# A change to a kernel

A Trainium2 kernel in raw Bass. Each change is traced through the code before it is run; then its result is given, and at the end why.

## The inputs

From the reference program:

~~~python
kernel_name = 'mk_prb_d1_jaxref_r4_e9b5a7'
_drawn_inputs = setup_inputs
def setup_inputs(seed: int=0):
    np.random.seed(seed)
    _w = jnp.asarray
    def _L0_attn_setup():
        import jax, jax.numpy as jnp
        import numpy as np
        D_MODEL = 256
        N_HEAD = 16
        SEQ = 512
        BATCH = 2
        key = jax.random.key(seed)
        x = jax.random.normal(key, (BATCH, SEQ, D_MODEL), dtype=jnp.float32)
        return {'x': x}
    _L0_attn_in = _L0_attn_setup()
    def _L0_ffn_setup():
        import jax, jax.numpy as jnp
        import numpy as np
        LORA_DIM = 16
        LORA_TOKEN_INDEX = 1
        B, S, D, H = (4, 512, 256, 1024)
        key = jax.random.key(seed)
        ks = jax.random.split(key, 6)
        x = jax.random.normal(ks[0], (B, S, D), dtype=jnp.float32)
        W1 = jax.random.normal(ks[1], (H, D), dtype=jnp.float32) * 0.02
        b1 = jnp.zeros((H,), dtype=jnp.float32)
        W2 = jax.random.normal(ks[2], (D, H), dtype=jnp.float32) * 0.02
        b2 = jnp.zeros((D,), dtype=jnp.float32)
        scale = jnp.asarray(0.001, dtype=jnp.float32)
        return {'x': x, 'W1': W1, 'b1': b1, 'W2': W2, 'b2': b2, 'scale': scale}
    _L0_ffn_in = _L0_ffn_setup()
    _d = {'L0_attn_x': _L0_attn_in['x'], 'L0_ffn_W1': _L0_ffn_in['W1'], 'L0_ffn_b1': _L0_ffn_in['b1'], 'L0_ffn_W2': _L0_ffn_in['W2'], 'L0_ffn_b2': _L0_ffn_in['b2'], 'L0_ffn_scale': _L0_ffn_in['scale']}
    _x0 = _d['L0_attn_x']
    _d['L0_attn_x'] = jax.random.normal(jax.random.fold_in(jax.random.key(seed), 1), (8, 1024, 256), dtype=_x0.dtype)
    del _x0
    return _d
def setup_inputs(seed=0):
    import zlib
    import numpy as np
    out = dict(_drawn_inputs(seed))
    spreads = {'L0_ffn_b1': (0.0, 0.313), 'L0_ffn_b2': (0.0, 0.1)}
    factors = {}
    for name, (base, spread) in spreads.items():
        noise = np.random.default_rng([zlib.crc32(name.encode()), seed]).standard_normal(out[name].shape)
        drawn = base * np.exp(spread * noise) if base else spread * noise
        out[name] = jnp.asarray(drawn.astype(out[name].dtype))
    for name, factor in factors.items():
        out[name] = (out[name] * factor).astype(out[name].dtype)
    return out
~~~

## The kernel

This version passes the check below. Parts that the changes do not touch are left out, as marked.

~~~python
from contextlib import ExitStack
import concourse.bass as bass
from concourse import mybir
FP32 = mybir.dt.float32
FP32R = mybir.dt.float32r
FP16 = mybir.dt.float16
I32 = mybir.dt.int32
ALU = mybir.AluOpType
ACT = mybir.ActivationFunctionType
B, S, D, HID = 8, 1024, 256, 1024
P = 128
HEADS, HD = 16, 16
NT = S // P
DT = D // P
MT = HID // P
BANK = 512
GH = 4
GROUPS = HEADS // GH
VW = 32
QSCALE = 1024.0
EXP_SCALE = HD ** -0.5 / QSCALE ** 2
EPS = 1e-5
CHUNK = 512
TB = CHUNK // P
NLORA = 4
HEAD_ROWS = 4 * HD
SLOTS = [
# ... lines 28 to 37 left out
NS = len(SLOTS)
HALF_DONE = (3, NS - 1)
SEQ = NS * GROUPS
ALL = B * SEQ
RING = 3
assert all(sum(n for _, _, n in segs) == BANK for segs in SLOTS)
assert sum(n for segs in SLOTS for _, _, n in segs) == sum(S - P * kb for kb in range(NT))
def columns(i):
    at = 0
    for kb, q0, n in SLOTS[i]:
        yield kb, q0, n, at, q0 == kb * P
        at += n
DIAG = [sum(c[4] for c in columns(i)) for i in range(NS)]
def masks_before(slot):
    return 2 * (slot // NS * sum(DIAG) + sum(DIAG[:slot % NS]))
PAIRS = SEQ // 2
BETWEEN = {
# ... lines 55 to 57 left out
BEHIND = {
    0: [("ffn1", 0, 0, 1)],
    1: [("ffn1", 0, 1, MT)],
    2: [("ffn2", 0, 0, 6, 12)],
    3: [("ffn2", 0, 0, 12, 18)],
    4: [("ffn2", 0, 0, 18, 24)],
    5: [("ffn2", 0, 1, 0, 6)],
    6: [("ffn2", 0, 1, 6, 11), ("xn", 0)],
    7: [("ffn2", 0, 1, 11, 16), ("xn", 1)],
    8: [("ffn2", 0, 1, 16, 20), ("xn", 2)],
    9: [("ffn2", 0, 1, 20, 24), ("xn", 3)],
    10: [("ffn1", 1, 0, MT)],
    11: [("ffn2", 1, 0, 6, 12)],
    12: [("ffn2", 1, 0, 12, 18)],
    13: [("ffn2", 1, 0, 18, 24)],
    14: [("ffn2", 1, 1, 0, 6)],
    15: [("ffn2", 1, 1, 6, 12)],
    16: [("ffn2", 1, 1, 12, 18)],
    17: [("ffn2", 1, 1, 18, 24)],
}
FIRST_BETWEEN = {**BETWEEN, 2: [], 3: [("ffn2", 0, 0, 0, 6)]}
FIRST_BEHIND = {
    **BEHIND,
    0: [],
    1: [],
    2: [("ffn1", 0, 0, MT)],
    3: [("ffn2", 0, 0, 6, 12)],
    4: [("ffn2", 0, 0, 12, 18)],
    5: [("ffn2", 0, 0, 18, 24)],
    6: [("ffn2", 0, 1, 0, 6), ("xn", 0)],
    7: [("ffn2", 0, 1, 6, 12), ("xn", 1)],
    8: [("ffn2", 0, 1, 12, 18), ("xn", 2)],
    9: [("ffn2", 0, 1, 18, 24), ("xn", 3)],
}
def bursts(b):
    return (1, 10) if b else (2, 10)
FFN2_PASSES = 3 * MT
LN_STATS, LN_RSTD, LN_APPLY, ADD_B2 = 2, 3, (3, 4), (5, 7)
SCALE_ODD, ADD_M1, SPLIT_XT, SPLIT_M1, ADD_M2, COPY_V, SPLIT_M2 = 10, 10, 11, 13, 15, 16, (17, 0)
PIECES = 4
XT_USES = 4
EARLY = (4, 2)
GELUS = 4
def early_before(b, c):
    return sum(EARLY) * b + sum(EARLY[:c])
def work_of(table, b, p):
    for what, *arg in table.get(p, ()):
        if what != "xn" or b + 1 < B:
            yield what, b + (what == "xn"), *arg
def between(b, p):
    return work_of(BETWEEN if b else FIRST_BETWEEN, b, p)
def behind(b, p):
    return work_of(BEHIND if b else FIRST_BEHIND, b, p)
def heads_of(g):
    return slice(2 * GH * (g // 2) + g % 2, 2 * GH * (g // 2 + 1), 2)
def _uses():
    pieces = [("xn", 0, u) for u in range(XT_USES)]
    for b in range(B):
        for p in range(PAIRS):
            for what, of, *key in (*between(b, p), *behind(b, p)):
                if what == "ffn1":
                    pieces += [(what, of, key[0], m) for m in range(*key[1:])]
                elif what == "xn" or key[3] == FFN2_PASSES:
                    pieces.append((what, of, *key[:2]))
    bank, had, end = {}, [0, 0], {}
    for piece in pieces:
        what, b, *key = piece
        at = sum(key) % 2 if what == "ffn1" else key[1] if what == "ffn2" else key[0] % 2 if b == 0 else 0
        bank[piece] = at, had[at]
        had[at] += 1
        end[piece] = len(end)
    return {piece: (*bank[piece], end[piece]) for piece in bank}
USE = _uses()
assert len(USE) == XT_USES * B + B * (2 * MT + 2 * DT)
STACK_DMAS = 2 + GH
STORE_DMAS = 3
QUARTERS = P // VW
OUT_DMAS = QUARTERS * DT * 2
def attention_ffn(nc, x, w1t, w2t, b1, b2, scale, out):
    ctx = ExitStack()
    with ctx:
        def sb(name, shape, dt=FP32):
            return ctx.enter_context(nc.sbuf_tensor(name, shape, dt))
        def pb(name, shape):
            return ctx.enter_context(nc.psum_tensor(name, shape, FP32))
        def sem(name):
            return ctx.enter_context(nc.semaphore(name))
        k_dram = nc.dram_tensor("k_dram", [B, HEADS, HD, 2, S], FP16, kind="Internal").ap()
        q_dram = nc.dram_tensor("q_dram", [B, HEADS, HD, 2, 2, S], FP16, kind="Internal").ap()
        even_dram = nc.dram_tensor("even_dram", [B, 2 * NLORA, D], FP32, kind="Internal").ap()
        q_stack = sb("q_stack", [P, 2, 2, S], FP16)
        k_stack = sb("k_stack", [P, 2, 2, S], FP16)
        probs = sb("probs", [P, RING, GH, BANK])
        v_ones = sb("v_ones", [P, NT, HEADS, VW])
        xn = sb("xn", [P, NT, D])
        xt_w2 = sb("xt_w2", [P, DT * S])
        xt = xt_w2[:, :].rearrange("p (t s) -> p t s", t=DT)
        w2 = xt_w2[:, :].rearrange("p (t o) -> p t o", t=MT)
        w1 = sb("w1", [P, DT, HID])
        xt_hi = sb("xt_hi", [P, DT, S], FP32R)
        xt_lo = sb("xt_lo", [P, DT, S], FP32R)
        xt_pair = sb("xt_pair", [P, 2, DT, S], FP16)
        w1_hi = sb("w1_hi", [P, DT, HID], FP32R)
        w1_lo = sb("w1_lo", [P, DT, HID], FP32R)
        w2_hi = sb("w2_hi", [P, MT, D], FP32R)
        w2_lo = sb("w2_lo", [P, MT, D], FP32R)
        gelu = sb("gelu", [P, GELUS, CHUNK])
        g_hi = sb("g_hi", [P, MT, CHUNK], FP32R)
        g_lo = sb("g_lo", [P, MT, CHUNK], FP32R)
        even = sb("even", [P, 2 * NLORA, D])
        odd = sb("odd", [P, DT, 2 * NLORA])
        acc = sb("acc", [P, 2, DT, S // VW, VW])
        o_sb = sb("o_sb", [P, BANK])
        rden = sb("rden", [P, BANK // VW, 1])
        o_norm = sb("o_norm", [P, BANK // VW, HD])
        stats = sb("stats", [P, NT, 6])
        mean_var = sb("mean_var", [P, NT, 2])
        var_eps = sb("var_eps", [P, NT, 1])
        rstd = sb("rstd", [P, NT, 1])
        newton = sb("newton", [P, NT, 1])
        ident = sb("ident", [P, P])
        b1_sb = sb("b1_sb", [P, MT])
        b2_sb = sb("b2_sb", [P, DT, VW])
        scale_sb = sb("scale_sb", [P, 1])
        scores = pb("scores", [P, 2, 2 * BANK])
        o_ps = pb("o_ps", [P, 2, BANK])
        work = pb("work", [P, 2, BANK])
        consts_in, b1_in = sem("consts_in"), sem("b1_in")
        ident_zero, ident_made, v_ones_made = sem("ident_zero"), sem("ident_made"), sem("v_ones_made")
        x_in = [sem(f"x_in{i}") for i in range(4)]
        acc_in, w1_in, w2_in = sem("acc_in"), sem("w1_in"), sem("w2_in")
        stacks_in = [sem("stacks_in0"), sem("stacks_in1")]
        even_out, even_in, out_stored = sem("even_out"), sem("even_in"), sem("out_stored")
        xn_half_ready = sem("xn_half_ready")
        pair_out = [sem(f"pair_out{t}") for t in range(DT)]
        scores_ready, exp_done, masked, pv_done = sem("scores_ready"), sem("exp_done"), sem("masked"), sem("pv_done")
        o_evac = [sem("o_evac0"), sem("o_evac1")]
        work_ready = sem("work_ready")
        work_free = [sem("work_free0"), sem("work_free1")]
        g_split, m2_added, gelu_early = sem("g_split"), sem("m2_added"), sem("gelu_early")
        w1_ready, w2_ready = sem("w1_ready"), sem("w2_ready")
        xn_ready, pair_ready, xt_split, v_ready = sem("xn_ready"), sem("pair_ready"), sem("xt_split"), sem("v_ready")
        o_added, ffn_added, w2_half_free = sem("o_added"), sem("ffn_added"), sem("w2_half_free")
        chain = sem("chain")
        block = ctx.enter_context(nc.Block())
        def x_quarter(eng, b, i):
            blocks = slice(NT // 4 * i, NT // 4 * (i + 1))
            eng.dma_start(xn[:, blocks, :], x[b, :, :].rearrange("(t p) d -> p t d", p=P)[:, blocks, :])\
               .then_inc(x_in[i], 16)
        def acc_quarter(eng, b, j):
            eng.dma_start(acc[VW * j:VW * (j + 1), b % 2, :, :, :],
                          x[b, :, :].rearrange("(a r) (t j c) -> j r t a c", r=VW, t=DT, j=QUARTERS)[j]).then_inc(acc_in, 16)
        def q_part(eng, b, t, part):
            heads = slice(HEADS // DT * t, HEADS // DT * (t + 1))
            eng.dma_start(q_dram[b, heads, :, :, part, :].rearrange("h c a s -> (h c) a s"),
                          xt_pair[:, part, t, :].unsqueeze(1).broadcast_to([P, 2, S])).then_inc(pair_out[t], 16)
        def stacks_half(eng, b, g, h):
            rows = slice(HEAD_ROWS * h, HEAD_ROWS * (h + 1))
            eng.dma_start(q_stack[rows, g % 2, :, :],
                          q_dram[b, heads_of(g), :, :, :, :].rearrange("(u h) c a e s -> h (c a e) u s", h=2)[h])\
               .then_inc(stacks_in[g % 2], 16)
            for u in range(GH // 2):
                eng.dma_start(k_stack[rows, g % 2, u, :],
                              k_dram[b, heads_of(g), :, :, :].rearrange("(u h) c a s -> u h (c a) s", h=2)[u, h]
                              .unsqueeze(1).broadcast_to([2 * HD, 2, S])).then_inc(stacks_in[g % 2], 16)
        @block.sync
        def _(sp):
            def load_x(b):
                for i in range(4):
                    x_quarter(sp, b, i)
            def load_acc(b):
                for j in range(QUARTERS):
                    acc_quarter(sp, b, j)
            def store_acc(b, half, t):
                sp.wait_ge(o_added, 2 * (GROUPS * b + 2 * t + 1) + half + 1)
                sp.wait_ge(ffn_added, 2 * DT * b + DT * half + t + 1)
                rows = slice(BANK // VW * half, BANK // VW * (half + 1))
                for j in range(QUARTERS):
                    sp.dma_start(out[b, :, :].rearrange("(a r) (t j c) -> j r t a c", r=VW, t=DT, j=QUARTERS)[j, :, t, rows, :],
                                 acc[VW * j:VW * (j + 1), b % 2, t, rows, :]).then_inc(out_stored, 16)
            def load_w1():
                sp.dma_start(w1[:, :, :], w1t.rearrange("(t p) h -> p t h", p=P)).then_inc(w1_in, 16)
            def load_w2():
                sp.dma_start(w2, w2t.rearrange("(t p) o -> p t o", p=P)).then_inc(w2_in, 16)
            def store_even(b):
                sp.dma_start(even_dram[b, :, :], xn[1:1 + 4 * NLORA:2, 0, :]).then_inc(even_out, 16)
            def load_even(b):
                sp.wait_ge(even_out, 16 * b + 16)
                sp.dma_start(even[:, :, :], even_dram[b, :, :].partition_broadcast(P)).then_inc(even_in, 16)
            def store_k(b, t):
                heads = slice(HEADS // DT * t, HEADS // DT * (t + 1))
                sp.wait_ge(pair_ready, DT * b + t + 1)
                sp.dma_start(k_dram[b, heads, :, :, :].rearrange("h c a s -> (h c) a s"),
                             xt_pair[:, :, t, :]).then_inc(pair_out[t], 16)
            def store_heads(b, t):
                store_k(b, t)
                for part in range(2):
                    q_part(sp, b, t, part)
            def load_stacks(b, g):
                sp.wait_ge(pair_out[g // 2], 16 * STORE_DMAS * (b + 1))
                for h in range(2):
                    stacks_half(sp, b, g, h)
            def scored(slots):
                sp.wait_ge(scores_ready, 2 * slots)
            x_quarter(sp, 0, 0)
            x_quarter(sp, 0, 2)
            load_w1()
            sp.wait_ge(xn_half_ready, 1)
            store_even(0)
# ... lines 267 to 275 left out
            for b in range(B):
# ... lines 277 to 281 left out
                    load_w1()
                if b:
                    store_acc(b - 1, 1, 1)
                scored(SEQ * b + NS)
                load_stacks(b, 2)
                if more:
                    if b:
                        sp.wait_ge(out_stored, 16 * OUT_DMAS * b)
                    load_acc(b + 1)
                    sp.wait_ge(xn_ready, b + 2)
                    store_even(b + 1)
                    sp.wait_ge(m2_added, b + 1)
                    load_even(b + 1)
                store_acc(b, 0, 0)
                scored(SEQ * b + 2 * NS)
                load_stacks(b, 3)
                if more:
                    store_heads(b + 1, 0)
                    store_heads(b + 1, 1)
                    sp.wait_ge(xt_split, b + 2)
                    load_w2()
                    scored(SEQ * b + 3 * NS)
                    load_stacks(b + 1, 0)
                store_acc(b, 1, 0)
                store_acc(b, 0, 1)
                if more:
                    scored(SEQ * (b + 1))
                    load_stacks(b + 1, 1)
            store_acc(B - 1, 1, 1)
            sp.wait_ge(out_stored, 16 * OUT_DMAS * B)
        @block.gpsimd
        def _(pool):
            pool.memset(ident[:, :], 0.0).then_inc(ident_zero, 1)
            pool.memset(v_ones[:, :, :, HD:HD + 1], 1.0)
            pool.memset(v_ones[:, :, :, HD + 1:VW], 0.0).then_inc(v_ones_made, 1)
            pool.wait_ge(ident_zero, 1)
            pool.affine_select(out=ident[:, :], in_=ident[:, :], compare_op=ALU.not_equal, fill=1.0, base=0,
                               pattern=[[-1, P]], channel_multiplier=1).then_inc(ident_made, 1)
            for slot in range(ALL):
                if not DIAG[slot % NS]:
                    continue
                for half in range(2):
                    pool.wait_ge(exp_done, 2 * slot + half + 1)
                    for _, _, _, at, diagonal in columns(slot % NS):
                        if diagonal:
                            blk = probs[:, slot % RING, 2 * half:2 * half + 2, at:at + P]
                            pool.affine_select(out=blk, in_=blk, compare_op=ALU.is_ge, fill=0.0, base=0,
                                               pattern=[[0, 2], [1, P]], channel_multiplier=-1).then_inc(masked, 1)
        @block.scalar
        def _(act):
            def exps(slot):
                for half in range(2):
                    act.wait_ge(scores_ready, 2 * slot + half + 1)
                    act.activation(probs[:, slot % RING, 2 * half:2 * half + 2, :].rearrange("p h q -> p (h q)"),
                                   scores[:, half, :], ACT.Exp, scale=EXP_SCALE).then_inc(exp_done, 1)
            def copy_v(g):
                act.copy(v_ones[:, :, heads_of(g), 0:HD],
                         xn[:, :, :].rearrange("p t (h d) -> p t h d", h=HEADS)[:, :, heads_of(g), :]).then_inc(v_ready, 1)
            def gelus(b, c):
                for m in range(MT):
                    bank, had, end = USE["ffn1", b, c, m]
                    done = MT * (2 * b + c) + m
                    if m < EARLY[c]:
                        act.wait_ge(work_free[bank], had + 1)
                        act.activation(gelu[:, m % GELUS, :], gelu[:, m % GELUS, :], ACT.Gelu,
                                       bias=b1_sb[:, m:m + 1]).then_inc(gelu_early, 1)
                        continue
                    act.wait_ge(work_ready, end + 1)
                    act.wait_ge(g_split, done + 1 - GELUS)
                    act.activation(gelu[:, m % GELUS, :], work[:, bank, :], ACT.Gelu,
                                   bias=b1_sb[:, m:m + 1]).then_inc(work_free[bank], 1)
            x_quarter(act, 0, 1)
            x_quarter(act, 0, 3)
            act.dma_start(scale_sb[:, :], scale.partition_broadcast(P)).then_inc(consts_in, 16)
            act.dma_start(b1_sb[:, :], b1).then_inc(b1_in, 16)
            for j in range(QUARTERS):
                act.dma_start(b2_sb[VW * j:VW * (j + 1), :, :],
                              b2.rearrange("(t j c) -> j t c", t=DT, j=QUARTERS)[j].partition_broadcast(VW))\
                   .then_inc(consts_in, 16)
                acc_quarter(act, 0, j)
            act.wait_ge(xn_ready, 1)
            act.wait_ge(v_ones_made, 1)
            copy_v(0)
            act.wait_ge(pair_ready, 1)
            q_part(act, 0, 0, 1)
            copy_v(1)
            act.wait_ge(pair_out[0], 16 * STORE_DMAS)
            stacks_half(act, 0, 0, 1)
            copy_v(2)
            copy_v(3)
            exps(0)
            exps(1)
            act.wait_ge(b1_in, 16)
            for b in range(B):
                for p in range(PAIRS):
                    slot = SEQ * b + 2 * p
                    for ahead in (slot + 2, slot + 3):
                        if ahead < ALL:
                            exps(ahead)
                    if p in bursts(b):
                        gelus(b, bursts(b).index(p))
        @block.tensor
        def _(pe):
            def bank_for(*piece):
                bank, had, _ = USE[piece]
                if had:
                    pe.wait_ge(work_free[bank], had)
                return bank
            def scores_of(slot):
                b, g, i = slot // SEQ, slot // NS % GROUPS, slot % NS
                if i == 0:
                    pe.wait_ge(stacks_in[g % 2], 16 * STACK_DMAS * (2 * b + g // 2 + 1))
                for half in range(2):
                    if 2 * slot + half >= 2:
                        pe.wait_ge(exp_done, 2 * slot + half - 1)
                    for kb, q0, n, at, _ in columns(i):
                        for h in range(2):
                            rows = slice(HEAD_ROWS * h, HEAD_ROWS * (h + 1))
                            last = pe.matmul(scores[:, half, h * BANK + at:h * BANK + at + n],
                                             k_stack[rows, g % 2, half, kb * P:(kb + 1) * P],
                                             q_stack[rows, g % 2, half, q0:q0 + n], start=at == 0, stop=True,
                                             skip_group_check=True)
                    last.then_inc(scores_ready, 1)
            def times_v(slot):
                b, g, i = slot // SEQ, slot // NS % GROUPS, slot % NS
                if i == 0:
                    pe.wait_ge(v_ready, GROUPS * b + g + 1)
                pe.wait_ge(exp_done, 2 * slot + 2)
                masks = masks_before(slot) + DIAG[i]
                for kb, q0, n, at, diagonal in columns(i):
                    half = q0 // BANK
                    if diagonal:
                        masks += 1
                        pe.wait_ge(masked, masks)
                    if kb == 0 and slot >= NS:
                        pe.wait_ge(o_evac[half], GROUPS * b + g)
                    for j in range(GH):
                        last = pe.matmul(o_ps[VW * j:VW * (j + 1), half, q0 % BANK:q0 % BANK + n],
                                         v_ones[:, kb, heads_of(g).start + 2 * j, :], probs[:, slot % RING, j, at:at + n],
                                         start=kb == 0, stop=True, skip_group_check=True)
                last.then_inc(pv_done, 1)
            def ffn1(b, c, first, until):
                tok = slice(CHUNK * c, CHUNK * (c + 1))
                if c == 0 and first == 0:
                    pe.wait_ge(w1_ready, b + 1)
                    pe.wait_ge(xt_split, b + 1)
                for m in range(first, until):
                    hid = slice(P * m, P * (m + 1))
                    bank = bank_for("ffn1", b, c, m)
                    passes = [(w, xx, t) for t in range(DT) for w, xx in ((w1_hi, xt_hi), (w1_hi, xt_lo), (w1_lo, xt_hi))]
                    for n, (w, xx, t) in enumerate(passes):
                        last = pe.matmul(work[:, bank, :], w[:, t, hid], xx[:, t, tok],
                                         start=n == 0, stop=n == len(passes) - 1)
                    last.then_inc(work_ready, 1)
            def ffn2(b, c, t, first, until):
                if first == 0 and t == 0:
                    pe.wait_ge(w2_ready, 2 * b + 1)
                bank = bank_for("ffn2", b, c, t) if first == 0 else USE["ffn2", b, c, t][0]
                cols = slice(P * t, P * (t + 1))
                passes = [(gg, w, m) for m in range(MT) for gg, w in ((g_hi, w2_hi), (g_lo, w2_hi), (g_hi, w2_lo))]
                for n in range(first, until):
                    gg, w, m = passes[n]
                    if t == 0 and n % 3 == 0:
                        pe.wait_ge(g_split, MT * (2 * b + c) + m + 1)
                    if t == 0 and n == FFN2_PASSES // 2:
                        pe.wait_ge(w2_ready, 2 * b + 2)
                    last = pe.matmul(work[:, bank, :], w[:, m, cols], gg[:, m, :],
                                     start=n == 0, stop=n == FFN2_PASSES - 1)
                    if (c, t, n) == (1, 1, FFN2_PASSES // 2 - 1):
                        last.then_inc(w2_half_free, 1)
                if until == FFN2_PASSES:
                    last.then_inc(work_ready, 1)
            def transpose_xn(b, u):
                if b == 0 and u == 0:
                    pe.wait_ge(xn_half_ready, 1)
                else:
                    pe.wait_ge(xn_ready, b + 1)
                bank = bank_for("xn", b, u)
                for t in range(BANK // P):
                    last = pe.transpose(work[:, bank, P * t:P * (t + 1)],
                                        xn[:, 4 * (u % 2) + t, P * (u // 2):P * (u // 2 + 1)], ident[:, :])
                last.then_inc(work_ready, 1)
            pe.wait_ge(ident_made, 1)
            for u in range(XT_USES):
                transpose_xn(0, u)
            scores_of(0)
            scores_of(1)
            for b in range(B):
                for p in range(PAIRS):
                    slot = SEQ * b + 2 * p
                    if slot + 2 < ALL:
                        scores_of(slot + 2)
                    end = (b, p) == (B - 1, PAIRS - 1)
                    if not end:
                        times_v(slot)
                        times_v(slot + 1)
                    for what, of, *arg in between(b, p):
                        ffn2(of, *arg)
                    if slot + 3 < ALL:
                        scores_of(slot + 3)
                    for what, of, *arg in behind(b, p):
                        if what == "ffn1":
                            ffn1(of, *arg)
                        elif what == "ffn2":
                            ffn2(of, *arg)
                        else:
                            transpose_xn(of, *arg)
                    if end:
                        times_v(slot)
                        times_v(slot + 1)
        @block.vector
        def _(dve):
            links = [0]
            def link(ins):
                links[0] += 1
                ins.then_inc(chain, 1)
                dve.wait_ge(chain, links[0])
            def ln_stats(b):
                for t in range(NT):
                    if t % (NT // 4) == 0:
                        dve.wait_ge(x_in[t // (NT // 4)], 16 * b + 16)
                    ins = dve.bn_stats(stats[:, t, :], xn[:, t, :])
                link(ins)
                for t in range(NT):
                    ins = dve.bn_aggr(mean_var[:, t, :], stats[:, t, :])
                link(ins)
            def ln_rstd():
                link(dve.tensor_scalar(var_eps[:, :, :], mean_var[:, :, 1:2], EPS, None, ALU.add))
                link(dve.tensor_scalar(newton[:, :, :].bitcast(I32), var_eps[:, :, :].bitcast(I32), 1, None,
                                       ALU.logical_shift_right))
                link(dve.tensor_scalar(rstd[:, :, :].bitcast(I32), newton[:, :, :].bitcast(I32), -1.0,
                                       float(0x5F3759DF), ALU.mult, ALU.add))
                for _ in range(3):
                    link(dve.scalar_tensor_tensor(newton[:, :, :], rstd[:, :, :], -0.5, rstd[:, :, :], ALU.mult, ALU.mult))
                    link(dve.tensor_tensor(newton[:, :, :], newton[:, :, :], var_eps[:, :, :], ALU.mult))
                    link(dve.scalar_tensor_tensor(rstd[:, :, :], newton[:, :, :], 1.5, rstd[:, :, :], ALU.add, ALU.mult))
            def ln_apply(half, done):
                for t in range(NT // 2 * half, NT // 2 * (half + 1)):
                    ins = dve.tensor_scalar(xn[:, t, :], xn[:, t, :], mean_var[:, t, 0:1], rstd[:, t, :],
                                            ALU.subtract, ALU.mult)
                if done is not None:
                    ins.then_inc(done, 1)
            def evac_xt(b, u):
                bank, _, end = USE["xn", b, u]
                dve.wait_ge(work_ready, end + 1)
                dve.tensor_copy(xt[:, u // 2, BANK * (u % 2):BANK * (u % 2 + 1)], work[:, bank, :])\
                   .then_inc(work_free[bank], 1)
            def evacuated(*piece):
                bank, had, _ = USE[piece]
                dve.wait_ge(work_free[bank], had + 1)
            def split_pair(b, t):
                evacuated("xn", b, 2 * t)
                evacuated("xn", b, 2 * t + 1)
                dve.wait_ge(pair_out[t], 16 * STORE_DMAS * b)
                link(dve.tensor_scalar(xt_pair[:, 0, t, :], xt[:, t, :], QSCALE, None, ALU.mult))
                dve.scalar_tensor_tensor(xt_pair[:, 1, t, :], xt[:, t, :], QSCALE, xt_pair[:, 0, t, :],
                                         ALU.mult, ALU.subtract).then_inc(pair_ready, 1)
            def split(hi, lo, full, done):
                link(dve.tensor_copy(hi, full))
                dve.tensor_tensor(lo, full, hi.bitcast(FP32), ALU.subtract).then_inc(done, 1)
            def scale_odd():
                rows = xt[:, :, 2:2 + 4 * NLORA:2]
                link(dve.tensor_scalar(odd[:, :, :], rows, scale_sb[:, 0:1], None, ALU.mult))
            def split_pieces(hi, lo, full, done, count=PIECES):
                n = hi.shape[1] // count
                pieces = [slice(n * i, n * (i + 1)) for i in range(count)]
                for cols in pieces:
                    ins = dve.tensor_copy(hi[:, cols], full[:, cols])
                link(ins)
                for cols in pieces:
                    ins = dve.tensor_tensor(lo[:, cols], full[:, cols], hi[:, cols].bitcast(FP32), ALU.subtract)
                ins.then_inc(done, 1)
            def split_xt():
                split_pieces(xt_hi[:, :, :].rearrange("p t s -> p (t s)"), xt_lo[:, :, :].rearrange("p t s -> p (t s)"),
                             xt_w2[:, :], xt_split)
            def copy_v(g):
                dve.tensor_copy(v_ones[:, :, heads_of(g), 0:HD],
                                xn[:, :, :].rearrange("p t (h d) -> p t h d", h=HEADS)[:, :, heads_of(g), :])\
                   .then_inc(v_ready, 1)
            def add_m1(b):
                dve.wait_ge(w1_in, 16 * b + 16)
                dve.wait_ge(even_in, 16 * b + 16)
                for t in range(DT):
                    for i in range(NLORA):
                        part = w1[:, t, D * i:D * (i + 1)]
                        ins = dve.scalar_tensor_tensor(part, even[:, i, :], odd[:, t, i:i + 1], part, ALU.mult, ALU.add)
                link(ins)
            def split_m1():
                split_pieces(w1_hi[:, :, :].rearrange("p t h -> p (t h)"), w1_lo[:, :, :].rearrange("p t h -> p (t h)"),
                             w1[:, :, :].rearrange("p t h -> p (t h)"), w1_ready)
            def add_m2(b):
# ... lines 573 to 576 left out
                for t in range(DT):
                    for i in range(NLORA):
                        part = w2_v[:, :, t, cols * i:cols * (i + 1)]
                        ins = dve.scalar_tensor_tensor(
                            part, even[:, NLORA + i, :].rearrange("p (a c) -> p c a", c=step),
                            odd[:, t, NLORA + i:NLORA + i + 1], part, ALU.mult, ALU.add)
                ins.then_inc(m2_added, 1)
                dve.wait_ge(m2_added, b + 1)
            def split_m2(half):
                rows = slice(MT // 2 * half, MT // 2 * (half + 1))
                split_pieces(w2_hi[:, rows, :].rearrange("p t o -> p (t o)"), w2_lo[:, rows, :].rearrange("p t o -> p (t o)"),
                             w2[:, rows, :].rearrange("p t o -> p (t o)"), w2_ready, PIECES // 2)
            def add_b2(b, t):
                dve.wait_ge(acc_in, 16 * QUARTERS * (b + 1))
                part = acc[:, b % 2, t, :, :]
                link(dve.tensor_tensor(part, part, b2_sb[:, t, :].unsqueeze(1).broadcast_to([P, S // VW, VW]), ALU.add))
            def evac_o(slot):
                b, g, half = slot // SEQ, slot // NS % GROUPS, HALF_DONE.index(slot % NS)
                dve.wait_ge(pv_done, slot + 1)
                dve.transpose(o_sb[:, :], o_ps[:, half, :]).then_inc(o_evac[half], 1)
                dve.wait_ge(o_evac[half], slot // NS + 1)
                o_t = o_sb[:, :].rearrange("p (a c) -> p a c", c=VW)
                link(dve.reciprocal(rden[:, :, :], o_t[:, :, HD:HD + 1]))
                link(dve.tensor_tensor(o_norm[:, :, :], o_t[:, :, 0:HD],
                                       rden[:, :, :].broadcast_to([P, BANK // VW, HD]), ALU.mult))
                part = acc[:, b % 2, g // 2, BANK // VW * half:BANK // VW * (half + 1), HD * (g % 2):HD * (g % 2 + 1)]
                dve.tensor_tensor(part, part, o_norm[:, :, :], ALU.add).then_inc(o_added, 1)
                dve.wait_ge(o_added, 2 * (slot // NS) + half + 1)
            def add_ffn(b, c, t):
                bank, _, end = USE["ffn2", b, c, t]
                dve.wait_ge(work_ready, end + 1)
                dve.transpose(o_sb[:, :], work[:, bank, :]).then_inc(work_free[bank], 1)
                evacuated("ffn2", b, c, t)
                part = acc[:, b % 2, t, CHUNK // VW * c:CHUNK // VW * (c + 1), :]
                dve.tensor_tensor(part, part, o_sb[:, :].rearrange("p (a c) -> p a c", c=VW), ALU.add)\
                   .then_inc(ffn_added, 1)
                dve.wait_ge(ffn_added, 2 * DT * b + DT * c + t + 1)
            def copy_early(b, c, first, until):
                for m in range(first, min(until, EARLY[c])):
                    bank, _, end = USE["ffn1", b, c, m]
                    dve.wait_ge(work_ready, end + 1)
                    dve.tensor_copy(gelu[:, m % GELUS, :], work[:, bank, :]).then_inc(work_free[bank], 1)
            def split_gelu(b, c):
                for m in range(MT):
                    if m < EARLY[c]:
                        dve.wait_ge(gelu_early, early_before(b, c) + m + 1)
                    else:
                        evacuated("ffn1", b, c, m)
                    split(g_hi[:, m, :], g_lo[:, m, :], gelu[:, m % GELUS, :], g_split)
# ... lines 626 to 630 left out
            for t in range(DT):
                for half in range(2):
# ... lines 633 to 635 left out
                    ins = dve.scalar_tensor_tensor(xt_pair[:, 1, t, tok], work[:, half, :], QSCALE,
                                                   xt_pair[:, 0, t, tok], ALU.mult, ALU.subtract)
                ins.then_inc(pair_ready, 1)
                for half in range(2):
                    evac_xt(0, 2 * t + half)
            dve.wait_ge(consts_in, 16 * (1 + QUARTERS))
            for u in range(XT_USES):
                evacuated("xn", 0, u)
# ... lines 644 to 647 left out
            for b in range(B):
                more = b + 1 < B
                for p in range(PAIRS):
                    slot = SEQ * b + 2 * p
                    end = (b, p) == (B - 1, PAIRS - 1)
                    def evac_slots():
                        for s in (slot, slot + 1):
                            if s % NS in HALF_DONE:
                                evac_o(s)
# ... lines 657 to 659 left out
                    if b == 0 and p == 0:
                        add_m2(0)
                    if b == 0 and p == 1:
                        for t in range(DT):
                            add_b2(0, t)
                    if p not in bursts(b) and not end:
                        evac_slots()
                    if p == SPLIT_M2[1] and b or (b, p) == (0, 1):
                        split_m2(1 if b else 0)
                    for what, of, *arg in behind(b, p):
                        if what == "ffn1":
                            copy_early(of, *arg)
                            if arg[2] == MT:
                                split_gelu(of, arg[0])
                        elif what == "ffn2" and arg[3] == FFN2_PASSES:
                            add_ffn(of, *arg[:2])
                        elif what == "xn":
                            evac_xt(of, *arg)
                            if arg[0] == 1:
                                split_pair(of, 0)
                    if b == 0 and p == bursts(b)[0]:
                        split_m2(1)
                    if p in bursts(b) or end:
                        evac_slots()
                    if more:
                        if p == bursts(b)[1]:
                            split_pair(b + 1, 1)
                        if p == LN_STATS:
                            ln_stats(b + 1)
                        if p == LN_RSTD:
                            ln_rstd()
                        if p == LN_APPLY[0]:
                            ln_apply(0, None)
                        if p == LN_APPLY[1]:
                            ln_apply(1, xn_ready)
                        if p in ADD_B2:
                            add_b2(b + 1, ADD_B2.index(p))
                        if p == SCALE_ODD:
                            scale_odd()
                        if p == SPLIT_XT:
                            split_xt()
                        if p == COPY_V:
                            for g in range(GROUPS - 1):
# ... lines 703 to 711 left out
def kernel(**inputs):
# ... lines 713 to 724 left out
    args = [nc.dram_tensor(n, a.shape, mybir.dt.from_np(a.dtype), kind="ExternalInput").ap() for n, a in arrays.items()]
    args.append(nc.dram_tensor("out", (B, S, D), FP32, kind="ExternalOutput").ap())
# ... lines 727 to 730 left out
~~~

## The check

Each version is built for the chip and then run in the instruction-level simulator with its race detector on. The run must end, and the outputs must be finite and agree with the reference within bounds. A version can fail by a data race, a semaphore race, a deadlock, NaN or inf, wrong values, a read of memory that it has not written, or a refusal by the build. The simulator fills memory that was never written with NaN and refuses most reads of bytes that still belong to an earlier tile. The race detector takes semaphore waits and drains, with what follows from them, as order. Queue order serves between TensorE's matmuls and transposes, except in the row-tile case below; on another engine it does not order a compute instruction's write after an earlier compute instruction's read, whatever the distance. It also counts as data races, when nothing orders them, two engines on one PSUM bank and 32-partition quadrant, reads included; two matmuls from different row tiles of one tiling mode into one bank and quadrant; and two Pool instructions in which different Q7 cores both read or both write the same 16 partitions, the cores being counted from each operand's start partition. A wait on an engine's compute instruction covers its earlier compute instructions. Most reads of SBUF or PSUM bytes last written under another tensor's name are refused, padding included.

## Change 1, to the kernel above

~~~diff
--- before.py
+++ after.py
@@ -62,11 +62,11 @@
     3: [("ffn2", 0, 0, 12, 18)],
     4: [("ffn2", 0, 0, 18, 24)],
     5: [("ffn2", 0, 1, 0, 6)],
-    6: [("ffn2", 0, 1, 6, 11), ("xn", 0)],
-    7: [("ffn2", 0, 1, 11, 16), ("xn", 1)],
-    8: [("ffn2", 0, 1, 16, 20), ("xn", 2)],
-    9: [("ffn2", 0, 1, 20, 24), ("xn", 3)],
-    10: [("ffn1", 1, 0, MT)],
+    6: [("ffn2", 0, 1, 6, 12)],
+    7: [("ffn2", 0, 1, 12, 18)],
+    8: [("ffn2", 0, 1, 18, 24)],
+    9: [("ffn1", 1, 0, 1)],
+    10: [("ffn1", 1, 1, MT)],
     11: [("ffn2", 1, 0, 6, 12)],
     12: [("ffn2", 1, 0, 12, 18)],
     13: [("ffn2", 1, 0, 18, 24)],
@@ -84,51 +84,47 @@
     3: [("ffn2", 0, 0, 6, 12)],
     4: [("ffn2", 0, 0, 12, 18)],
     5: [("ffn2", 0, 0, 18, 24)],
-    6: [("ffn2", 0, 1, 0, 6), ("xn", 0)],
-    7: [("ffn2", 0, 1, 6, 12), ("xn", 1)],
-    8: [("ffn2", 0, 1, 12, 18), ("xn", 2)],
-    9: [("ffn2", 0, 1, 18, 24), ("xn", 3)],
+    6: [("ffn2", 0, 1, 0, 6)],
+    7: [("ffn2", 0, 1, 6, 12)],
+    8: [("ffn2", 0, 1, 12, 18)],
+    9: [("ffn2", 0, 1, 18, 24)],
+    10: [("ffn1", 1, 0, MT)],
 }
 def bursts(b):
     return (1, 10) if b else (2, 10)
 FFN2_PASSES = 3 * MT
-LN_STATS, LN_RSTD, LN_APPLY, ADD_B2 = 2, 3, (3, 4), (5, 7)
+LN_STATS, LN_RSTD, LN_APPLY, TURN_XN, SPLIT_PAIR, ADD_B2 = 2, 3, (3, 4), (4, 6), (8, 9), (17, 17)
 SCALE_ODD, ADD_M1, SPLIT_XT, SPLIT_M1, ADD_M2, COPY_V, SPLIT_M2 = 10, 10, 11, 13, 15, 16, (17, 0)
 PIECES = 4
 XT_USES = 4
-EARLY = (4, 2)
+EARLY = (4, 4)
 GELUS = 4
 def early_before(b, c):
     return sum(EARLY) * b + sum(EARLY[:c])
-def work_of(table, b, p):
-    for what, *arg in table.get(p, ()):
-        if what != "xn" or b + 1 < B:
-            yield what, b + (what == "xn"), *arg
 def between(b, p):
-    return work_of(BETWEEN if b else FIRST_BETWEEN, b, p)
+    return (BETWEEN if b else FIRST_BETWEEN).get(p, ())
 def behind(b, p):
-    return work_of(BEHIND if b else FIRST_BEHIND, b, p)
+    return (BEHIND if b else FIRST_BEHIND).get(p, ())
 def heads_of(g):
     return slice(2 * GH * (g // 2) + g % 2, 2 * GH * (g // 2 + 1), 2)
 def _uses():
     pieces = [("xn", 0, u) for u in range(XT_USES)]
     for b in range(B):
         for p in range(PAIRS):
-            for what, of, *key in (*between(b, p), *behind(b, p)):
+            for what, *key in (*between(b, p), *behind(b, p)):
                 if what == "ffn1":
-                    pieces += [(what, of, key[0], m) for m in range(*key[1:])]
-                elif what == "xn" or key[3] == FFN2_PASSES:
-                    pieces.append((what, of, *key[:2]))
+                    pieces += [(what, b, key[0], m) for m in range(*key[1:])]
+                elif key[3] == FFN2_PASSES:
+                    pieces.append((what, b, *key[:2]))
     bank, had, end = {}, [0, 0], {}
     for piece in pieces:
-        what, b, *key = piece
-        at = sum(key) % 2 if what == "ffn1" else key[1] if what == "ffn2" else key[0] % 2 if b == 0 else 0
+        at = piece[-1] % 2
         bank[piece] = at, had[at]
         had[at] += 1
         end[piece] = len(end)
     return {piece: (*bank[piece], end[piece]) for piece in bank}
 USE = _uses()
-assert len(USE) == XT_USES * B + B * (2 * MT + 2 * DT)
+assert len(USE) == XT_USES + B * (2 * MT + 2 * DT)
 STACK_DMAS = 2 + GH
 STORE_DMAS = 3
 QUARTERS = P // VW
@@ -144,6 +140,7 @@
             return ctx.enter_context(nc.semaphore(name))
         k_dram = nc.dram_tensor("k_dram", [B, HEADS, HD, 2, S], FP16, kind="Internal").ap()
         q_dram = nc.dram_tensor("q_dram", [B, HEADS, HD, 2, 2, S], FP16, kind="Internal").ap()
+        xt_dram = nc.dram_tensor("xt_dram", [B, 2, P, NT // 2, DT, QUARTERS, VW], FP32, kind="Internal").ap()
         even_dram = nc.dram_tensor("even_dram", [B, 2 * NLORA, D], FP32, kind="Internal").ap()
         q_stack = sb("q_stack", [P, 2, 2, S], FP16)
         k_stack = sb("k_stack", [P, 2, 2, S], FP16)
@@ -161,6 +158,7 @@
         w1_lo = sb("w1_lo", [P, DT, HID], FP32R)
         w2_hi = sb("w2_hi", [P, MT, D], FP32R)
         w2_lo = sb("w2_lo", [P, MT, D], FP32R)
+        xn_turned = sb("xn_turned", [P, NT // 2, DT, QUARTERS, VW])
         gelu = sb("gelu", [P, GELUS, CHUNK])
         g_hi = sb("g_hi", [P, MT, CHUNK], FP32R)
         g_lo = sb("g_lo", [P, MT, CHUNK], FP32R)
@@ -169,13 +167,12 @@
         acc = sb("acc", [P, 2, DT, S // VW, VW])
         o_sb = sb("o_sb", [P, BANK])
         rden = sb("rden", [P, BANK // VW, 1])
-        o_norm = sb("o_norm", [P, BANK // VW, HD])
         stats = sb("stats", [P, NT, 6])
         mean_var = sb("mean_var", [P, NT, 2])
         var_eps = sb("var_eps", [P, NT, 1])
         rstd = sb("rstd", [P, NT, 1])
         newton = sb("newton", [P, NT, 1])
-        ident = sb("ident", [P, P])
+        ident = xn_turned[:, 0, 0, :, :].rearrange("p k r -> p (k r)")
         b1_sb = sb("b1_sb", [P, MT])
         b2_sb = sb("b2_sb", [P, DT, VW])
         scale_sb = sb("scale_sb", [P, 1])
@@ -186,6 +183,7 @@
         ident_zero, ident_made, v_ones_made = sem("ident_zero"), sem("ident_made"), sem("v_ones_made")
         x_in = [sem(f"x_in{i}") for i in range(4)]
         acc_in, w1_in, w2_in = sem("acc_in"), sem("w1_in"), sem("w2_in")
+        turned, turned_out, xt_in = sem("turned"), sem("turned_out"), sem("xt_in")
         stacks_in = [sem("stacks_in0"), sem("stacks_in1")]
         even_out, even_in, out_stored = sem("even_out"), sem("even_in"), sem("out_stored")
         xn_half_ready = sem("xn_half_ready")
@@ -257,6 +255,17 @@
                 sp.wait_ge(pair_out[g // 2], 16 * STORE_DMAS * (b + 1))
                 for h in range(2):
                     stacks_half(sp, b, g, h)
+            def store_turned(b, half):
+                sp.wait_ge(turned, 2 * (b - 1) + half + 1)
+                sp.dma_start(xt_dram[b, half, :, :, :, :, :].rearrange("p n t k r -> p (n t k r)"),
+                             xn_turned[:, :, :, :, :].rearrange("p n t k r -> p (n t k r)")).then_inc(turned_out, 16)
+            def load_xt(b, half):
+                sp.wait_ge(turned_out, 16 * (2 * (b - 1) + half + 1))
+                for t in range(DT):
+                    for k in range(QUARTERS):
+                        sp.dma_start(xt[VW * k:VW * (k + 1), t, BANK * half:BANK * (half + 1)],
+                                     xt_dram[b, half, :, :, t, k, :].rearrange("(i c) n r -> c n i r", i=QUARTERS))\
+                          .then_inc(xt_in, 16)
             def scored(slots):
                 sp.wait_ge(scores_ready, 2 * slots)
             x_quarter(sp, 0, 0)
@@ -285,14 +294,17 @@
                 scored(SEQ * b + NS)
                 load_stacks(b, 2)
                 if more:
-                    if b:
-                        sp.wait_ge(out_stored, 16 * OUT_DMAS * b)
-                    load_acc(b + 1)
                     sp.wait_ge(xn_ready, b + 2)
                     store_even(b + 1)
+                    store_turned(b + 1, 0)
                     sp.wait_ge(m2_added, b + 1)
                     load_even(b + 1)
                 store_acc(b, 0, 0)
+                if more:
+                    store_turned(b + 1, 1)
+                    sp.wait_ge(w2_ready, 2 * b + 2)
+                    load_xt(b + 1, 0)
+                    load_xt(b + 1, 1)
                 scored(SEQ * b + 2 * NS)
                 load_stacks(b, 3)
                 if more:
@@ -302,6 +314,9 @@
                     load_w2()
                     scored(SEQ * b + 3 * NS)
                     load_stacks(b + 1, 0)
+                    if b:
+                        sp.wait_ge(out_stored, 16 * OUT_DMAS * b)
+                    load_acc(b + 1)
                 store_acc(b, 1, 0)
                 store_acc(b, 0, 1)
                 if more:
@@ -311,11 +326,11 @@
             sp.wait_ge(out_stored, 16 * OUT_DMAS * B)
         @block.gpsimd
         def _(pool):
-            pool.memset(ident[:, :], 0.0).then_inc(ident_zero, 1)
+            pool.memset(ident, 0.0).then_inc(ident_zero, 1)
             pool.memset(v_ones[:, :, :, HD:HD + 1], 1.0)
             pool.memset(v_ones[:, :, :, HD + 1:VW], 0.0).then_inc(v_ones_made, 1)
             pool.wait_ge(ident_zero, 1)
-            pool.affine_select(out=ident[:, :], in_=ident[:, :], compare_op=ALU.not_equal, fill=1.0, base=0,
+            pool.affine_select(out=ident, in_=ident, compare_op=ALU.not_equal, fill=1.0, base=0,
                                pattern=[[-1, P]], channel_multiplier=1).then_inc(ident_made, 1)
             for slot in range(ALL):
                 if not DIAG[slot % NS]:
@@ -451,19 +466,19 @@
                         last.then_inc(w2_half_free, 1)
                 if until == FFN2_PASSES:
                     last.then_inc(work_ready, 1)
-            def transpose_xn(b, u):
-                if b == 0 and u == 0:
+            def transpose_xn(u):
+                if u == 0:
                     pe.wait_ge(xn_half_ready, 1)
                 else:
-                    pe.wait_ge(xn_ready, b + 1)
-                bank = bank_for("xn", b, u)
+                    pe.wait_ge(xn_ready, 1)
+                bank = bank_for("xn", 0, u)
                 for t in range(BANK // P):
                     last = pe.transpose(work[:, bank, P * t:P * (t + 1)],
-                                        xn[:, 4 * (u % 2) + t, P * (u // 2):P * (u // 2 + 1)], ident[:, :])
+                                        xn[:, 4 * (u % 2) + t, P * (u // 2):P * (u // 2 + 1)], ident)
                 last.then_inc(work_ready, 1)
             pe.wait_ge(ident_made, 1)
             for u in range(XT_USES):
-                transpose_xn(0, u)
+                transpose_xn(u)
             scores_of(0)
             scores_of(1)
             for b in range(B):
@@ -475,17 +490,15 @@
                     if not end:
                         times_v(slot)
                         times_v(slot + 1)
-                    for what, of, *arg in between(b, p):
-                        ffn2(of, *arg)
+                    for what, *arg in between(b, p):
+                        ffn2(b, *arg)
                     if slot + 3 < ALL:
                         scores_of(slot + 3)
-                    for what, of, *arg in behind(b, p):
+                    for what, *arg in behind(b, p):
                         if what == "ffn1":
-                            ffn1(of, *arg)
-                        elif what == "ffn2":
-                            ffn2(of, *arg)
+                            ffn1(b, *arg)
                         else:
-                            transpose_xn(of, *arg)
+                            ffn2(b, *arg)
                     if end:
                         times_v(slot)
                         times_v(slot + 1)
@@ -529,9 +542,15 @@
             def evacuated(*piece):
                 bank, had, _ = USE[piece]
                 dve.wait_ge(work_free[bank], had + 1)
+            def turn_xn(half):
+                for n in range(2):
+                    blocks = slice(2 * n, 2 * n + 2)
+                    ins = dve.transpose(xn_turned[:, blocks, :, :, :].rearrange("p n t k r -> p (n t k r)"),
+                                        xn[:, NT // 2 * half + 2 * n:NT // 2 * half + 2 * n + 2, :]
+                                        .rearrange("p n d -> p (n d)"))
+                ins.then_inc(turned, 1)
             def split_pair(b, t):
-                evacuated("xn", b, 2 * t)
-                evacuated("xn", b, 2 * t + 1)
+                dve.wait_ge(xt_in, 32 * DT * QUARTERS * b)
                 dve.wait_ge(pair_out[t], 16 * STORE_DMAS * b)
                 link(dve.tensor_scalar(xt_pair[:, 0, t, :], xt[:, t, :], QSCALE, None, ALU.mult))
                 dve.scalar_tensor_tensor(xt_pair[:, 1, t, :], xt[:, t, :], QSCALE, xt_pair[:, 0, t, :],
@@ -597,10 +616,10 @@
                 dve.wait_ge(o_evac[half], slot // NS + 1)
                 o_t = o_sb[:, :].rearrange("p (a c) -> p a c", c=VW)
                 link(dve.reciprocal(rden[:, :, :], o_t[:, :, HD:HD + 1]))
-                link(dve.tensor_tensor(o_norm[:, :, :], o_t[:, :, 0:HD],
+                link(dve.tensor_tensor(o_t[:, :, 0:HD], o_t[:, :, 0:HD],
                                        rden[:, :, :].broadcast_to([P, BANK // VW, HD]), ALU.mult))
                 part = acc[:, b % 2, g // 2, BANK // VW * half:BANK // VW * (half + 1), HD * (g % 2):HD * (g % 2 + 1)]
-                dve.tensor_tensor(part, part, o_norm[:, :, :], ALU.add).then_inc(o_added, 1)
+                dve.tensor_tensor(part, part, o_t[:, :, 0:HD], ALU.add).then_inc(o_added, 1)
                 dve.wait_ge(o_added, 2 * (slot // NS) + half + 1)
             def add_ffn(b, c, t):
                 bank, _, end = USE["ffn2", b, c, t]
@@ -666,24 +685,18 @@
                         evac_slots()
                     if p == SPLIT_M2[1] and b or (b, p) == (0, 1):
                         split_m2(1 if b else 0)
-                    for what, of, *arg in behind(b, p):
+                    for what, *arg in behind(b, p):
                         if what == "ffn1":
-                            copy_early(of, *arg)
+                            copy_early(b, *arg)
                             if arg[2] == MT:
-                                split_gelu(of, arg[0])
-                        elif what == "ffn2" and arg[3] == FFN2_PASSES:
-                            add_ffn(of, *arg[:2])
-                        elif what == "xn":
-                            evac_xt(of, *arg)
-                            if arg[0] == 1:
-                                split_pair(of, 0)
+                                split_gelu(b, arg[0])
+                        elif arg[3] == FFN2_PASSES:
+                            add_ffn(b, *arg[:2])
                     if b == 0 and p == bursts(b)[0]:
                         split_m2(1)
                     if p in bursts(b) or end:
                         evac_slots()
                     if more:
-                        if p == bursts(b)[1]:
-                            split_pair(b + 1, 1)
                         if p == LN_STATS:
                             ln_stats(b + 1)
                         if p == LN_RSTD:
@@ -692,8 +705,17 @@
                             ln_apply(0, None)
                         if p == LN_APPLY[1]:
                             ln_apply(1, xn_ready)
-                        if p in ADD_B2:
-                            add_b2(b + 1, ADD_B2.index(p))
+                            dve.wait_ge(xn_ready, b + 2)
+                        for half in range(2):
+                            if p == TURN_XN[half]:
+                                if b or half:
+                                    dve.wait_ge(turned_out, 16 * (2 * b + half))
+                                turn_xn(half)
+                        if p in SPLIT_PAIR:
+                            split_pair(b + 1, SPLIT_PAIR.index(p))
+                        for t in range(DT):
+                            if p == ADD_B2[t]:
+                                add_b2(b + 1, t)
                         if p == SCALE_ODD:
                             scale_odd()
                         if p == SPLIT_XT:
~~~

### Trace

1. The hunks, in the diff's order.
- `BEHIND`, `FIRST_BEHIND`: the `xn` work goes; ffn2 passes are regrouped; `ffn1` of c=1 splits over p=9 and 10 for b≥1.
- Constants: `TURN_XN`, `SPLIT_PAIR` are new, `ADD_B2` becomes (17, 17), `EARLY` becomes (4, 4).
- `_uses`: `work` bank is `piece[-1] % 2`; `xn` pieces remain only for batch 0.
- Buffers: `xt_dram` and `xn_turned` are new, `o_norm` goes, `ident` becomes a view of `xn_turned`.
- Semaphores: `turned`, `turned_out`, `xt_in`.
- SP: `store_turned` and `load_xt` are added; `load_acc` with its `out_stored` wait moves later.
- PE: `transpose_xn` serves batch 0 only.
- DVE: `turn_xn`; `split_pair` waits on `xt_in`; `evac_o` normalises in place; `add_b2` moves to p=17.

2. Space. KiB per partition: stacks 16, `probs` 24, `v_ones` 16, `xn`, `xt_w2`, `w1` 24, `xt_hi`/`xt_lo` 16, `xt_pair` 8, w1 and w2 halves 32, `gelu` 8, `g_hi`/`g_lo` 32, `even` 8, `acc` 16, `o_sb` 2, `xn_turned` 4. That is 206 KiB = 210944 bytes. The small ones (`odd` 64, `rden` 64, `stats` 192, `mean_var` 64, three of 32, `b1_sb` 32, `b2_sb` 256, `scale_sb` 4) add 772, giving 211716. The Trainium skill's SBUF page gives about 208 KiB usable, 212992 bytes. It fits by about 1,100.

3. The pass tables. For b≥1, ffn2 (0,1) now runs 0–6, 6–12, 12–18, 18–24 at p=5..8; for b=0 at p=6..9. `ffn1` c=1 covers m=0 at p=9 and m=1..7 at p=10 for b≥1, and m=0..7 at p=10 for b=0. The count is 4 + 8·(16+4) = 164, which the new assert states. `BETWEEN` is left out, but its two missing 0–6 ranges are not touched.

4. Does the ffn1 burst deadlock with the new banks? m=0 takes bank 0, last held by ffn2 (0,0), freed at `add_ffn`. DVE copies m=0..3 out and frees banks 0, 1, 0, 1; PE can then run m=4 and m=5. ACT's in-place GELU for m=0..3 follows `work_free`, then m=4 waits `g_split` ≥ done-3, which is the split of m=0, run by DVE after `copy_early`. m=6 needs the bank freed by ACT's m=4. The chain moves. `early_before(b, 1)` is 8b+4, matching four early GELUs per c. `g_hi` is overwritten at p=10 after `add_ffn` of (0,1), whose `work_ready` wait covers PE's reads.

5. Does the turned path compute the transpose? A 32×32 block transpose gives `xn_turned[32i+c, n, t, k, r]` = `xn[32i+r, n, 128t+32k+c]`. The load places it at `xt[32k+c, t, 512·half + 128n + 32i + r]`, the value of token 128(4·half+n)+32i+r, channel 128t+32k+c. That is right. The destination is [32, 512] and the source [32, 4, 4, 32]; `stacks_half` likewise copies a [32, 2, S] source into a [64, S] destination, so equal element order is accepted.

6. Ordering of that path. `turn_xn(0)` at p=4 follows `dve.wait_ge(xn_ready, b + 2)`. For b≥1 it also waits `turned_out` ≥ 32b, all earlier stores; `turn_xn(1)` waits 16(2b+1), the first store. `store_turned(b+1, 1)` is issued only after `turned` ≥ 2b+2, hence after the first store landed, so each of these counts is exact. `load_xt` waits `w2_ready` ≥ 2b+2, so DVE has finished reading `w2`. Sixteen loads add 256, and `split_pair(b+1, t)` waits 32·2·4·(b+1) = 256(b+1). `load_w2` comes after `xt_split`. These close.

7. `ident` under `xn_turned`: Pool writes it through the same tensor; DVE's waits on `work_ready` in the batch-0 evacuations precede the first `turn_xn` at p=4, so PE's reads are done. `evac_o` in place: the reciprocal and the multiply are each joined by `link`, the overlap is exact, and the wait on `o_added` precedes the next write of `o_sb`.

8. SP progress. `store_turned(b+1, 0)` needs DVE p=4; `store_acc(b, 0, 0)` needs `o_added` 8b+3, given at slot 36b+12, p=6; `turn_xn(1)` at p=6 needs only the earlier store. `split_pair` at p=8 needs `load_xt`, which needs DVE through p=6. `add_b2` at p=17 needs `load_acc`, behind `scored(SEQ * b + 27)` and `xt_split` of p=11. No cycle appears.

9. Does the moved `sp.wait_ge(out_stored, 16 * OUT_DMAS * b)` still cover batch b-1? `OUT_DMAS` is 4·2·2 = 16, so it waits for 256b. Before the change it stood ahead of `store_acc(b, 0, 0)`: at b=1 exactly 16 stores of batch 0 had been issued, 256 in all, and only all of them could meet it. Now `store_acc(b, 0, 0)` is issued first and its four DMAs add up to 64. At b=1 the issued total is 320, and the wait is for 256.

10. Can something else prove batch 0's stores complete? `store_acc(0, 1, 1)` is issued at the start of b=1, its only increment is on `out_stored`, and no printed wait on that semaphore lies between. Its four DMAs and those of `store_acc(1, 0, 0)` can be in flight together. The Trainium skill's DMA page says completion is not FIFO per issuing engine and warns that two DMAs sharing a semaphore can fill each other's count. So 256 can be met by batch 1's 64 while 64 of batch 0 are missing. Then `load_acc(2)` writes `acc[:, 0]`, which `store_acc(0, 1, 1)` still reads. The same holds for b=2..6. At b=0 the wait is skipped and `acc[:, 1]` has no earlier reader.

11. Weighing. The one fault found is the `out_stored` count, structural from b=1 on: different increments can meet one wait. The unordered overwrite of `acc` is its consequence. In time the old stores would normally have landed long before, so values would likely be right and only the detector would object. The forecast is a semaphore race at the moved wait, with a data race on `acc` as the alternative report; a pass remains possible if the detector goes by the increments as they actually arrived.

Verdict before the run: it fails with a semaphore race (chance of passing: 27 in 100).

### Result

The version passed the check. It also gave the right result on a Trainium2 chip.

## Why change 1 passed

A near version was refused by the build:

~~~text
ValueError: Unable to balance aps with more than 3 dims for APs xt_dram and xn_turned with shapes [32, 4, 4, 32] and [32, 4, 4, 32]; aps [[1024, 32], [128, 4], [32768, 4], [1, 32]] and [[1024, 32], [256, 4], [32, 4], [1, 32]]
  line 747, in kernel: attention_ffn(nc, *args)
  line 221, in attention_ffn: @block.sync
  line 299, in _: store_turned(b + 1, 0)
  line 262, in store_turned: sp.dma_start(xt_dram[b, t, :, BANK * half:BANK * (half + 1)]
~~~

From that version to this one (the hunks that bear on the fault; 3 others are left out):

~~~diff
--- before.py
+++ after.py
@@ -141,5 +141,5 @@
         k_dram = nc.dram_tensor("k_dram", [B, HEADS, HD, 2, S], FP16, kind="Internal").ap()
         q_dram = nc.dram_tensor("q_dram", [B, HEADS, HD, 2, 2, S], FP16, kind="Internal").ap()
-        xt_dram = nc.dram_tensor("xt_dram", [B, DT, P, S], FP32, kind="Internal").ap()
+        xt_dram = nc.dram_tensor("xt_dram", [B, 2, P, NT // 2, DT, QUARTERS, VW], FP32, kind="Internal").ap()
         even_dram = nc.dram_tensor("even_dram", [B, 2 * NLORA, D], FP32, kind="Internal").ap()
         q_stack = sb("q_stack", [P, 2, 2, S], FP16)
@@ -258,13 +258,13 @@
             def store_turned(b, half):
                 sp.wait_ge(turned, 2 * (b - 1) + half + 1)
-                for i in range(QUARTERS):
-                    for t in range(DT):
-                        sp.dma_start(xt_dram[b, t, :, BANK * half:BANK * (half + 1)]
-                                     .rearrange("(k c) (n i r) -> i c n k r", k=QUARTERS, i=QUARTERS, r=VW)[i],
-                                     xn_turned[VW * i:VW * (i + 1), :, t, :, :]).then_inc(turned_out, 16)
-            def load_xt(b):
-                sp.wait_ge(turned_out, 16 * 2 * QUARTERS * DT * b)
+                sp.dma_start(xt_dram[b, half, :, :, :, :, :].rearrange("p n t k r -> p (n t k r)"),
+                             xn_turned[:, :, :, :, :].rearrange("p n t k r -> p (n t k r)")).then_inc(turned_out, 16)
+            def load_xt(b, half):
+                sp.wait_ge(turned_out, 16 * (2 * (b - 1) + half + 1))
                 for t in range(DT):
-                    sp.dma_start(xt[:, t, :], xt_dram[b, t, :, :]).then_inc(xt_in, 16)
+                    for k in range(QUARTERS):
+                        sp.dma_start(xt[VW * k:VW * (k + 1), t, BANK * half:BANK * (half + 1)],
+                                     xt_dram[b, half, :, :, t, k, :].rearrange("(i c) n r -> c n i r", i=QUARTERS))\
+                          .then_inc(xt_in, 16)
             def scored(slots):
                 sp.wait_ge(scores_ready, 2 * slots)
~~~

The place most easily broken is the DRAM round trip that replaces the PE transposes. The message says that the builder could not balance these two patterns, which it prints with four dimensions each. The near `store_turned` paired [32, 4, 4, 32] with [32, 4, 4, 32], with steps 128 and 32768 on one side and 256 and 32 on the other. The DRAM side merges nowhere; on the tile side only the steps 32 and 1 join, into runs of 128, which leaves three dimensions with the partitions.

Now `xt_dram` has the tile's own layout, and `"p n t k r -> p (n t k r)"` makes both sides [128, 1024]. The permutation moves to `load_xt`: its source is written with four dimensions, but the steps 1024 and 256 join (1024 = 256·4), which leaves three; the destination `xt[VW * k:VW * (k + 1), t, BANK * half:BANK * (half + 1)]` has two. The passing kernel's `acc_quarter` has that form: a source written with four dimensions, of which the steps 256 and 128 join, into a contiguous tile.

The run reported no race at the moved `out_stored` wait; why the detector accepts it is not shown. A likely protection on the chip, not run separately: stores and `load_acc` all split 32 rows over k = 16, so each engine takes the same partitions on one SP ring. The DMA page says descriptors start in order there and an earlier one has finished reading when a later one completes. That is short of a guarantee before the later one's first write.

The trace in hindsight. Step 10 went wrong: "256 can be met by batch 1's 64 while 64 of batch 0 are missing". Every store here has a slowest dimension of 32, so k = 16 and each engine adds one per DMA. By the DMA page that increment lands after the engine's earlier writes, so batch 1's full 64 implies that all 16 engines finished batch 0. The earlier kernel had only 16 stores issued at its wait in b=1.

Step 11 then made such a skew "structural" and gave it the verdict, without asking what SP had already waited for, or whether `load_acc` runs on the same engines and partitions.

Step 5 closed `load_xt` by `stacks_half`, whose source is written with three dimensions; `acc_quarter` was the fitting precedent. Its rule that "equal element order is accepted" is too wide: the near `store_turned` had equal shapes on both sides and was refused. `store_turned`'s shapes, where the near version failed, were never counted. The sum in step 2 is right, and the about 1,100 bytes left are less than the 1536 that separate `ident` and `o_norm` would take.

To carry over. When a layout permutation goes through DRAM, count the dimensions left after merging on both sides of each DMA. When a wait on a shared DMA semaphore moves past further issues, work out k and the engine shares before calling the overshoot a certain failure.
